# A change to a kernel

A Trainium2 kernel in raw Bass for eight cores. Each change is traced through the code before it is run; then its result is given, and at the end why.

## The inputs

The reference program's inputs, by name, type and shape, before any split over the cores:

~~~text
x: float32 [32, 512, 512]
cond_1024: float32 [32, 512]
mask_BxS_bk0: bool [32, 512]
L0_cond_ada_w: float32 [512, 1536]
L0_cond_ada_b: float32 [1536]
L0_cond_ssm_w1: float32 [512, 512]
L0_cond_ssm_b1: float32 [512]
L0_cond_ssm_w2: float32 [512, 512]
L0_cond_ssm_b2: float32 [512]
L0_cond_bwd_w1: float32 [512, 512]
L0_cond_bwd_b1: float32 [512]
L0_cond_bwd_w2: float32 [512, 512]
L0_cond_bwd_b2: float32 [512]
L0_cond_ffada_w: float32 [512, 1536]
L0_cond_ffada_b: float32 [1536]
L0_cond_ff_w1: float32 [512, 1024]
L0_cond_ff_b1: float32 [1024]
L0_cond_ff_w2: float32 [1024, 512]
L0_cond_ff_b2: float32 [512]
~~~

## The kernel

This version passes the check below. Parts that the changes do not touch are left out, as marked.

~~~python
from contextlib import ExitStack
import concourse.bass as bass
from concourse import mybir
F32 = mybir.dt.float32
BF16 = mybir.dt.bfloat16
F32R = mybir.dt.float32r
U32 = mybir.dt.uint32
I32 = mybir.dt.int32
ALU = mybir.AluOpType
ACT = mybir.ActivationFunctionType
AX = mybir.AxisListType
CORES = 8
P = 128
EPS = 1e-6
DMA = 16
CAP = 288
def build(nc, x, cond, mask, ada_w, ada_b, ssm_w1, ssm_b1, ssm_w2, ssm_b2, bwd_w1, bwd_b1, bwd_w2, bwd_b2,
          ffada_w, ffada_b, ff_w1, ff_b1, ff_w2, ff_b2, out):
    B, S, D = x.shape
    T = B * S
    C = T // P
    K = D // P
    J = 4
    W = J * P
    N = C // J
    LAST = N - 1
    PER = P // B
    HID = ff_w1.shape[1]
    M = HID // P
    HALF = M // 2
    G = 3
    SLOTS = G * P
    GROUP = [min(P, CAP - P * g) for g in range(G)]
# ... lines 34 to 39 stand in the diff
        def sb(name, shape, dt=F32):
            return ctx.enter_context(nc.sbuf_tensor(name, shape, dt))
        def sem(name):
            return ctx.enter_context(nc.semaphore(name))
        w1_hi, w1_lo = sb("w1_hi", [P, K, HID], F32R), sb("w1_lo", [P, K, HID], F32R)
        w2_hi, w2_lo = sb("w2_hi", [P, M, D], F32R), sb("w2_lo", [P, M, D], F32R)
        with nc.sbuf_tensor("early", [P, 2 * K * D + 2 * D + P], F32) as first:
# ... lines 47 to 50 left out
        xhat = sb("xhat", [P, J, D])
        x_sb = sb("x_sb", [P, 2 * J, D])
        raw = sb("raw", [P, 4, J, D])
        table_a, table_b = sb("table_a", [P, 4, D]), sb("table_b", [P, 4, D])
        scale_a, shift_a, gate_a, b2_a = [table_a[:, i, :] for i in range(4)]
        scale_b, shift_b, gate_b, gate_b2 = [table_b[:, i, :] for i in range(4)]
        with nc.sbuf_tensor("finding", [P, 4 * W], F32) as finding:
# ... lines 58 to 60 left out
        bias_rows = first[0:1, 2 * K * D:2 * K * D + 2 * D]
        biases = first[0:2 * M, 2 * K * D + 2 * D:2 * K * D + 2 * D + P]
# ... lines 63 to 65 left out
        finder = finding[0:J, 3 * SLOTS:3 * SLOTS + P]
# ... lines 67 to 69 left out
        upto, before, ones = halves[:, 0:P], halves[:, P:2 * P], halves[:, 2 * P:3 * P]
        cond_sb, silu_sb = whole[0:B, 0, :], whole[0:B, 1, :]
        siluT = sb("siluT", [P, K, P])
        ident = sb("ident", [P, P])[:, :]
        ones_row, one = sb("ones_row", [1, P]), sb("one", [P, 1])
        b1_all = sb("b1_all", [P, 2 * M])
        b1_b, b1_a = b1_all[:, 0:M], b1_all[:, M:2 * M]
        mask_u8 = sb("mask_u8", [P, C], mask.dtype)
        mask_bf, mask_f = sb("mask_bf", [P, C], BF16), sb("mask_f", [P, C])
        totals = sb("totals", [J, P], BF16)
        col_total, edges, col_no = sb("col_total", [J, 1]), sb("edges", [J, 2]), sb("col_no", [J, 1])
        tallies = sb("tallies", [P, 2], BF16)
        slot_of, place = sb("slot_of", [P, G]), sb("place", [P, G])
# ... lines 83 to 89 stand in the diff
        var_eps, minus_half, rstd = sb("var_eps", [P, J]), sb("minus_half", [P, J]), sb("rstd", [P, J])
        ps_o = [ctx.enter_context(nc.psum_tensor(f"ps_o{j}", [P, 512], F32)) for j in range(J)]
        ps_h = [ctx.enter_context(nc.psum_tensor(f"ps_h{i}", [P, 512], F32)) for i in range(2)]
        ps_x = [ctx.enter_context(nc.psum_tensor(f"ps_x{i}", [P, 512], F32)) for i in range(2)]
        norm_d = nc.dram_tensor("norm_rows", [P * J, D], F32).ap()
        ssm_d = nc.dram_tensor("ssm_rows", [CAP, D], F32).ap()
        mid_d = nc.dram_tensor("mid_rows", [T, D], F32).ap()
        x_cols = x.rearrange("b s d -> (b s) d").rearrange("(p c) d -> p c d", c=C)
        mid_cols = mid_d.rearrange("(p c) d -> p c d", c=C)
        out_cols = out.rearrange("b s d -> (b s) d").rearrange("(p c) d -> p c d", c=C)
        mask_in, cond_in, rows_in, b1_in, b2_in, ff_b2_in = (
            sem("mask_in"), sem("cond_in"), sem("rows_in"), sem("b1_in"), sem("b2_in"), sem("ff_b2_in"))
        x0_in = [sem(f"x0_in{i}") for i in range(2)]
        x_in = [sem(f"x_in{t}") for t in range(1, N)]
        early_in = [sem(f"early_in{i}") for i in range(4)]
        w1_in, w2_in = [sem(f"w1_in{i}") for i in range(3)], [sem(f"w2_in{i}") for i in range(2)]
        third_in, bias_in = [sem(f"third_in{i}") for i in range(4)], [sem(f"bias_in{i}") for i in range(4)]
        ssm_in = [sem(f"ssm_in{i}") for i in range(4)]
        xa_in, norm_stored = sem("xa_in"), sem("norm_stored")
        xc_in = [sem(f"xc_in{g}") for g in range(G)]
        rows_stored, over_in = sem("rows_stored"), [sem(f"over_in{j}") for j in range(J)]
        out_stored = [sem(f"out_stored{t}") for t in range(N)]
        consts_set, zeros_set, ident_ready, ones_ready = (
            sem("consts_set"), sem("zeros_set"), sem("ident_ready"), sem("ones_ready"))
        silu_done, cond_turned, siluT_ready, b1_turned, b1_ready = (
            sem("silu_done"), sem("cond_turned"), sem("siluT_ready"), sem("b1_turned"), sem("b1_ready"))
        first_done, table_b_set, mods_done, tables_ready, gate_b2_ready, b2_summed = (
            sem("first_done"), sem("table_b_set"), sem("mods_done"), sem("tables_ready"), sem("gate_b2_ready"),
            sem("b2_summed"))
        w1_hi_ready, w1_lo_ready, w2_hi_ready, w2_lo_ready = (
            sem("w1_hi_ready"), sem("w1_lo_ready"), sem("w2_hi_ready"), sem("w2_lo_ready"))
        ring_hi_ready, ring_lo_ready, ring_used = sem("ring_hi_ready"), sem("ring_lo_ready"), sem("ring_used")
        dve_step, waited = sem("dve_step"), sem("waited")
        mask_ready, totals_ps, totals_ready, ranks_ps, col_hot_ready, found_ps, tok_ready = (
            sem("mask_ready"), sem("totals_ps"), sem("totals_ready"), sem("ranks_ps"), sem("col_hot_ready"),
            sem("found_ps"), sem("tok_ready"))
        counts_ready, over_ready, over_zeroed, over_gated = (
# ... lines 127 to 133 stand in the diff
                self.mean_done = sem(f"{tag}_mean_done")
                self.var_ready = sem(f"{tag}_var_ready")
                self.rstd_ready = sem(f"{tag}_rstd_ready")
                self.scaled = sem(f"{tag}_scaled")
                self.xhat_ready = sem(f"{tag}_xhat_ready")
                self.x_turned = sem(f"{tag}_x_turned")
                self.y_hi_ready = sem(f"{tag}_y_hi_ready")
                self.y_lo_ready = sem(f"{tag}_y_lo_ready")
                self.h_summed = sem(f"{tag}_h_summed")
                self.h_hi_ready = sem(f"{tag}_h_hi_ready")
                self.h_lo_ready = sem(f"{tag}_h_lo_ready")
                self.o_summed = sem(f"{tag}_o_summed")
                self.biased = sem(f"{tag}_biased")
                self.gated = sem(f"{tag}_gated")
                self.out_ready = sem(f"{tag}_out_ready")
# ... lines 149 to 151 left out
        def wait_alone(eng, semaphore, value):
            eng.wait_ge(semaphore, value)
            eng.sem_inc(waited, 1)
        def x_tile(t):
            return x_sb[:, J * (t % 2):J * (t % 2) + J, :]
# ... lines 157 to 171 left out
        def ring_raw(i):
            part = [1, 2, 3, 0][i // HALF]
            if i < M:
                return raw[:, part, :, P * (i % HALF):P * (i % HALF) + P]
            return raw[:, part, i % HALF, :]
        xa, xc, over, ssm_rows = raw[:, 0, :, :], raw[:, 0, 0:G, :], raw[:, 1, :, :], raw[:, 2, 0:G, :]
# ... lines 178 to 185 stand in the diff
                             ).then_inc(early_in[i], DMA)
            def w1_columns(w):
                return w.rearrange("(k p) n -> p k n", p=P)
            def w2_rows(w):
                return w.rearrange("(m p) n -> p m n", p=P)
# ... lines 191 to 203 stand in the diff
                sp.dma_start(x_tile(t), x_cols[:, J * t:J * t + J, :]).then_inc(x_in[t - 1], DMA)
            load_x(1)
            sp.dma_start(b2_a, to_all(ssm_b2)).then_inc(b2_in, DMA)
            sp.dma_start(gate_b2, to_all(bwd_b2)).then_inc(b2_in, DMA)
            for i, (to, vec) in enumerate(((gate_b, ffada_b[2 * D:3 * D]), (scale_a, ada_b[D:2 * D]),
                                           (shift_a, ada_b[0:D]), (gate_a, ada_b[2 * D:3 * D]))):
                sp.dma_start(to, to_all(vec)).then_inc(bias_in[i], DMA)
            def load_third(i, w, c):
                sp.dma_start(raw[:, i, :, :], third(w, c)).then_inc(third_in[i], DMA)
            sp.wait_ge(w1_lo_ready, HALF)
# ... lines 214 to 216 left out
            sp.wait_ge(w2_lo_ready, HALF)
# ... lines 218 to 256 left out
            with sp.If(masked > CAP):
                sp.sem_inc(again, 1)
                for r, (first, second) in enumerate((((ssm_w1, bwd_w1), (ssm_w2, bwd_w2)),
# ... lines 260 to 267 left out
                    for t in range(N):
# ... lines 269 to 271 left out
                        of = mid_cols if r else x_cols
                        sp.dma_start(x_tile(0), of[:, J * t:J * t + J, :]).then_inc(again_in, DMA)
                        sp.wait_ge(g_.out_ready, J * s + J)
                        to = out_cols if r else mid_cols
                        sp.dma_start(to[:, J * t:J * t + J, :], x_tile(0)).then_inc(again_stored, DMA)
                sp.wait_ge(again_stored, DMA * 2 * N)
        @block.gpsimd
        def _(pool):
# ... lines 280 to 284 left out
            pool.wait_ge(zeros_set, 1)
            nc.gpsimd.affine_select(out=ident, in_=ident, compare_op=ALU.not_equal, fill=1.0, base=0,
                                    pattern=[[-1, P]], channel_multiplier=1).then_inc(ident_ready, 1)
            count_up(diff, [[1, P]], 0, -1)
# ... lines 289 to 294 stand in the diff
                    nc.gpsimd.tensor_tensor(out=rstd[:, first:end], in0=var_eps[:, first:end],
                                            in1=minus_half[:, first:end], op=ALU.pow).then_inc(pipe.rstd_ready, 1)
            power(b, 0)
            for m in range(M):
# ... lines 299 to 306 left out
            nc.gpsimd.tensor_tensor(b2_a, b2_a, gate_b2, ALU.add).then_inc(b2_summed, 1)
# ... lines 308 to 317 left out
            for i in range(2 * M):
                pool.wait_ge(ring_hi_ready, i + 1)
                if i < M:
                    to, cut = ring_w1(ring_lo, i), ring_w1(ring_hi, i)
                else:
                    to, cut = ring_lo[:, i % RING, :], ring_hi[:, i % RING, :]
                nc.gpsimd.tensor_tensor(to, ring_raw(i), cut.bitcast(F32), ALU.subtract).then_inc(ring_lo_ready, 1)
                if i == M:
                    nc.gpsimd.memset(over, 0.0).then_inc(over_zeroed, 1)
            wait_alone(pool, over_zeroed, 1)
            wait_alone(pool, over_ready, 1)
            wait_alone(pool, rows_stored, G * DMA)
            for j in range(J):
                nc.gpsimd.indirect_dma_start(
                    out=over[:, j, :], out_offset=None, in_=ssm_d[0:CAP, :],
                    in_offset=bass.IndirectOffsetOnAxis(ap=over_no[:, j:j + 1], axis=0),
                    bounds_check=CAP - 1, oob_is_err=False).then_inc(over_in[j], DMA)
            power(b, 3)
            masked = outside(pool)
            with pool.If(masked > CAP):
                for s in range(2 * N):
                    power(g_, s)
# ... lines 340 to 347 stand in the diff
            def cut(to, of):
                return nc.scalar.activation(to, of, ACT.Copy)
            def cut_w1(m):
                cut(w1_cut(w1_hi, m), raw_w1(m)).then_inc(w1_hi_ready, 1)
            def cut_w2(m):
                act.wait_ge(w2_in[m // HALF], DMA)
                cut(w2_hi[:, m, :], raw_w2(m)).then_inc(w2_hi_ready, 1)
            def cut_input(pipe, t, banks=(0, 1, 0, 1), of=ps_x, width=W):
                for k in range(K):
                    act.wait_ge(pipe.x_turned, K * t + k + 1)
                    cut(y_hi[:, k, 0:width], of[banks[k]][:, 0:width]).then_inc(pipe.y_hi_ready, 1)
            def cut_hidden(pipe, s, b1, func, width=W, between=lambda m: None):
                for m in range(M):
                    act.wait_ge(pipe.h_summed, M * s + m + 1)
                    if m >= 2:
                        act.wait_ge(pipe.h_lo_ready, M * s + m - 1)
                    summed = ps_h[m % 2][:, 0:width]
                    nc.scalar.activation(whole[:, m % 2, 0:width], summed, func, bias=b1[:, m:m + 1])
                    nc.scalar.activation(h_hi[:, m, 0:width], summed, func, bias=b1[:, m:m + 1]
# ... lines 367 to 378 stand in the diff
                for i in (2 * m, 2 * m + 1):
                    if i < HALF:
                        act.wait_ge(w1_in[2], DMA)
                        cut_w1(HALF + i)
                    elif i < HALF + M:
                        cut_w2(i - HALF)
            cut_hidden(b, 0, b1_b, ACT.Gelu_apprx_tanh, W, cut_weights)
            cut_input(b, 1)
            cut_hidden(b, 1, b1_b, ACT.Gelu_apprx_tanh)
            load_table(ACT.Gelu)
            def cut_ring(i):
# ... lines 390 to 397 stand in the diff
                cut_ring(i)
            cut_input(a, 0, (0, 1, 0, 1), ps_x, CAP)
            cut_hidden(a, 0, b1_a, ACT.Gelu, CAP, lambda m: cut_ring(m + RING))
            load_table(ACT.Gelu_apprx_tanh)
            cut_ring(M + RING)
            cut_ring(M + RING + 1)
            cut_ring(M + RING + 2)
            for k in range(K):
                act.wait_ge(b.x_turned, K * 2 + k + 1)
                cut(y_hi[:, k, :], ps_x[k % 2][:, :]).then_inc(b.y_hi_ready, 1)
# ... lines 408 to 429 left out
        def _(dve):
            steps = [0]
            def link(ins):
                steps[0] += 1
                ins.then_inc(dve_step, 1)
                dve.wait_ge(dve_step, steps[0])
# ... lines 436 to 438 left out
            def measure(pipe, t, tokens, arrived=None):
                def variance(first, end):
                    dve.wait_ge(pipe.mean_done, J * t + end)
                    nc.vector.tensor_scalar(var_eps[:, first:end], mean_var[:, first:end, 1], EPS, None, ALU.add
                                            ).then_inc(pipe.var_ready, 1)
                for j in range(J + 1):
                    if j < J:
                        if arrived:
                            dve.wait_ge(arrived[j], DMA)
                        nc.vector.bn_stats(stats[:, j, :], tokens[:, j, :]).then_inc(pipe.stats_done, 1)
                    if j:
                        dve.wait_ge(pipe.stats_done, J * t + j)
                        nc.vector.bn_aggr(mean_var[:, j - 1, :], stats[:, j - 1, :]).then_inc(pipe.mean_done, 1)
                    if j == J - 1:
                        variance(0, j)
                    if j == J:
                        variance(j - 1, j)
            def scale(pipe, t, tokens, to, by):
                dve.wait_ge(pipe.mean_done, J * t + J)
                for j in range(J):
                    nc.vector.scalar_tensor_tensor(out=to[:, j, :], in0=tokens[:, j, :], scalar=mean_var[:, j, 0:1],
                                                   in1=by, op0=ALU.subtract, op1=ALU.mult).then_inc(pipe.scaled, 1)
            def normal(pipe, t, to, plus):
                for j in range(J):
                    dve.wait_ge(pipe.rstd_ready, 2 * t + 1 + (j == J - 1))
                    dve.wait_ge(pipe.scaled, J * t + j + 1)
                    nc.vector.scalar_tensor_tensor(out=to[:, j, :], in0=to[:, j, :], scalar=rstd[:, j:j + 1],
                                                   in1=plus, op0=ALU.mult, op1=ALU.add).then_inc(pipe.xhat_ready, 1)
            def low_input(pipe, t, banks=(0, 1, 0, 1), of=ps_x, width=W):
                for k in range(K):
                    dve.wait_ge(pipe.y_hi_ready, K * t + k + 1)
                    nc.vector.tensor_tensor(y_lo[:, k, 0:width], of[banks[k]][:, 0:width],
                                            y_hi[:, k, 0:width].bitcast(F32), ALU.subtract
                                            ).then_inc(pipe.y_lo_ready, 1)
            def low_hidden(pipe, s, between=lambda m: None, width=W):
                for m in range(M):
                    dve.wait_ge(pipe.h_hi_ready, M * s + m + 1)
                    nc.vector.tensor_tensor(h_lo[:, m, 0:width], whole[:, m % 2, 0:width],
# ... lines 477 to 506 stand in the diff
                nc.vector.tensor_copy(mask_bf[:, :], mask_u8[:, :]).then_inc(mask_ready, 1)
                link(nc.vector.tensor_copy(mask_f[:, :], mask_u8[:, :]))
                nc.vector.tensor_scalar(unmasked[:, :], mask_f[:, C - J:C], -NOT_MASKED, NOT_MASKED, ALU.mult, ALU.add)
                nc.vector.tensor_scalar(upto, diff, 0.0, None, ALU.is_ge).then_inc(mask_ready, 1)
                nc.vector.tensor_scalar(before, diff, 0.0, None, ALU.is_gt).then_inc(mask_ready, 1)
                with nc.allow_low_precision("counts up to 16 are exact"):
                    nc.vector.tensor_reduce(tallies[:, 0:1], mask_f[:, 0:C - J], AX.X, ALU.add)
# ... lines 514 to 536 stand in the diff
                found = ps_x[0][:, 0:SLOTS].rearrange("p (g i) -> p g i", g=G)
                slots = slot_of[:, :].rearrange("p (g o) -> p g o", o=1)
                link(nc.vector.tensor_tensor(upto_slot, found[:, :, 0:P - 1], slots.to_broadcast([P, G, P - 1]),
                                             ALU.is_le))
                link(nc.vector.tensor_reduce(place[:, :], upto_slot, AX.X, ALU.add))
# ... lines 542 to 556 stand in the diff
                nc.vector.scalar_tensor_tensor(out=to, in0=summed, scalar=plus, in1=to, op0=ALU.add, op1=ALU.add
                                               ).then_inc(tables_ready, 1)
            def based(t):
                nc.vector.tensor_tensor(x_tile(t), x_tile(t), table_b[:, 3:4, :].to_broadcast([P, J, D]), ALU.add
                                        ).then_inc(b.biased, 1)
            def gate_sub(t, j, summed, part=slice(0, D)):
                nc.vector.tensor_tensor(summed, summed, gate_b[:, part], ALU.mult).then_inc(b.gated, 1)
            def add_sub(t, j, summed, part=slice(0, D), more=0):
                dve.wait_ge(b.gated, J * t + j + 1 + more)
                to = x_tile(t)[:, j, part]
                nc.vector.tensor_tensor(to, summed, to, ALU.add).then_inc(b.out_ready, 1)
            def gate_tile(t):
                dve.wait_ge(b.biased, t + 1)
                dve.wait_ge(b.o_summed, t + 1)
                for j in range(J):
                    gate_sub(t, j, ps_o[j][:, :])
# ... lines 573 to 591 stand in the diff
            scale(a, 0, xa, xa, scale_a)
            low_input(b, 1)
            normal(a, 0, xa, shift_a)
            gate_tile(0)
            low_hidden(b, 1)
            based(1)
            dve.wait_ge(x_in[1], DMA)
            measure(b, 2, x_tile(2))
            scale(b, 2, x_tile(2), xhat, scale_b)
            low_input(a, 0, (0, 1, 0, 1), ps_x, CAP)
            normal(b, 2, xhat, shift_b)
# ... lines 603 to 611 stand in the diff
            dve.wait_ge(b2_summed, 1)
            for g in range(G):
# ... lines 614 to 632 stand in the diff
            normal(b, 3, xhat, shift_b)
            based(2)
            low_input(b, 3)
            gate_tile(2)
# ... lines 637 to 648 left out
            with dve.If(masked > CAP):
                dve.wait_ge(again, 1)
                for r in range(2):
# ... lines 652 to 659 left out
                    for t in range(N):
# ... lines 661 to 669 left out
                        for j in range(J):
# ... lines 671 to 679 left out
                            else:
# ... lines 681 to 686 left out
                                nc.vector.scalar_tensor_tensor(
                                    out=tokens[:, j, :], in0=ps_o[j][:, :], scalar=mask_f[:, J * t + j:J * t + j + 1],
                                    in1=tokens[:, j, :], op0=ALU.mult, op1=ALU.add).then_inc(g_.out_ready, 1)
                dve.wait_ge(again_in, DMA)
        @block.tensor
        def _(pe):
            def idle_matmuls(n):
                for _ in range(n):
                    nc.tensor.matmul(ps_h[0][:, 0:P], ident, ident, start=True, stop=True)
            pe.wait_ge(ident_ready, 1)
            idle_matmuls(4)
            pe.wait_ge(silu_done, 1)
# ... lines 699 to 709 stand in the diff
                        pe.wait_ge(early_in[2 * i + k // 2], DMA)
                    last = nc.tensor.matmul(ps_x[i][:, :], siluT[:, k, :], early[:, i, k, :], start=False,
# ... lines 712 to 717 stand in the diff
                for k in range(K):
                    last = nc.tensor.transpose(ps_o[k][:, P * j:P * j + P], xhat[:, j, P * k:P * k + P], ident)
                    if j == J - 1:
                        last.then_inc(b.x_turned, 1)
            def modulation(i, to):
                pe.wait_ge(third_in[i], DMA)
                for k in range(K):
                    last = nc.tensor.matmul(to[:, :], siluT[:, k, :], raw[:, i, k, :], start=(k == 0),
                                            stop=(k == K - 1))
                last.then_inc(mods_done, 1)
            def turn_chunk(pipe, t, k):
                if k == 0:
                    pe.wait_ge(pipe.xhat_ready, J * t + J)
                if k >= 2:
                    pe.wait_ge(pipe.y_lo_ready, K * t + k - 1)
                for j in range(J):
                    last = nc.tensor.transpose(ps_x[k % 2][:, P * j:P * j + P], xhat[:, j, P * k:P * k + P], ident)
                last.then_inc(pipe.x_turned, 1)
# ... lines 736 to 745 left out
            def layer1(pipe, s, between=lambda m: None):
                for m in range(M):
                    if m >= 2:
                        pe.wait_ge(pipe.h_hi_ready, M * s + m - 1)
                    if pipe is b and s == 0:
                        pe.wait_ge(w1_lo_ready, m + 1)
                    for k in range(K):
                        if m == 0:
                            pe.wait_ge(pipe.y_lo_ready, K * s + k + 1)
                        cut_hi, cut_lo = w1_hi[:, k, P * m:P * m + P], w1_lo[:, k, P * m:P * m + P]
                        to, hi, lo = ps_h[m % 2][:, :], y_hi[:, k, :], y_lo[:, k, :]
                        nc.tensor.matmul(to, cut_hi, hi, start=(k == 0), stop=False)
                        nc.tensor.matmul(to, cut_hi, lo, start=False, stop=False)
                        last = nc.tensor.matmul(to, cut_lo, hi, start=False, stop=(k == K - 1))
                    last.then_inc(pipe.h_summed, 1)
                    between(m)
            def add_products(j, m, to, part=slice(0, D)):
                hi, lo = h_hi[:, m, P * j:P * j + P], h_lo[:, m, P * j:P * j + P]
# ... lines 764 to 770 stand in the diff
                    pe.wait_ge(pipe.h_lo_ready, M * s + m + 1)
                    for j in range(J):
# ... lines 773 to 811 stand in the diff
            for m in range(M):
                if m >= 2:
                    pe.wait_ge(a.h_hi_ready, m - 1)
                pe.wait_ge(ring_lo_ready, m + 1)
                cut_hi, cut_lo = ring_w1(ring_hi, m), ring_w1(ring_lo, m)
                for k in range(K):
                    if m == 0:
                        pe.wait_ge(a.y_lo_ready, k + 1)
                    to, hi, lo = ps_h[m % 2][:, 0:CAP], y_hi[:, k, 0:CAP], y_lo[:, k, 0:CAP]
                    nc.tensor.matmul(to, cut_hi[:, k, :], hi, start=(k == 0), stop=False)
# ... lines 822 to 830 stand in the diff
                cut_hi, cut_lo = ring_hi[:, (M + m) % RING, :], ring_lo[:, (M + m) % RING, :]
                for g in range(G):
                    n = GROUP[g]
                    hi, lo, to = h_hi[:, m, P * g:P * g + n], h_lo[:, m, P * g:P * g + n], ps_o[g][0:n, :]
                    nc.tensor.matmul(to, hi, cut_hi, start=(m == 0), stop=False)
                    nc.tensor.matmul(to, hi, cut_lo, start=False, stop=False)
                    last = nc.tensor.matmul(to, lo, cut_hi, start=False, stop=(m == M - 1))
                last.then_inc(a.o_summed if m == M - 1 else ring_used, 1)
                if m in TURN_AFTER:
# ... lines 840 to 846 stand in the diff
                for m in range(M):
                    if j == 0:
                        pe.wait_ge(b.h_lo_ready, M * LAST + m + 1)
                    last = add_products(j, m, ps_o[j][:, :])
# ... lines 851 to 870 left out
def kernel(**inputs):
# ... lines 872 to 874 left out
    x, mask = np.asarray(inputs['x']), np.asarray(inputs['mask_BxS_bk0'])
    rows, length, features = x.shape
# ... lines 877 to 891 left out
    for core in range(CORES):
# ... lines 893 to 895 left out
~~~

## The check

Each version is built for the chip and then run in the instruction-level simulator with its race detector on. The run must end, and the outputs must be finite and agree with the reference within bounds. A version can fail by a data race, a semaphore race, a deadlock, NaN or inf, wrong values, a read of memory that it has not written, or a refusal by the build. The simulator fills memory that was never written with NaN and refuses most reads of bytes that still belong to an earlier tile. The race detector takes semaphore waits and drains, with what follows from them, as order. Queue order serves between TensorE's matmuls and transposes, except in the row-tile case below; on another engine it does not order a compute instruction's write after an earlier compute instruction's read, whatever the distance. It also counts as data races, when nothing orders them, two engines on one PSUM bank and 32-partition quadrant, reads included; two matmuls from different row tiles of one tiling mode into one bank and quadrant; and two Pool instructions in which different Q7 cores both read or both write the same 16 partitions, the cores being counted from each operand's start partition. A wait on an engine's compute instruction covers its earlier compute instructions. Most reads of SBUF or PSUM bytes last written under another tensor's name are refused, padding included.

## Change 1, to the kernel above

~~~diff
--- before.py
+++ after.py
@@ -34,6 +34,8 @@
     RING = 3
     NOT_MASKED = float(4 * T)
     TURN_AFTER = [2, 3, 4, 5]
+    LATE_TURN_AFTER = [3, 4, 5, 6]
+    GATE_AFTER, ADD_AFTER = [0, 2, 4, 5], [1, 3, 4, 6]
     assert HID == 2 * D and K == HALF == J and C == N * J and P % B == 0 and SLOTS - P < CAP <= SLOTS <= W
     ctx = ExitStack()
     with ctx:
@@ -83,7 +85,7 @@
         tok_no = sb("tok_no", [P, G], U32)
         unmasked = sb("unmasked", [P, J])
         over_no = sb("over_no", [P, J], U32)
-        last_count = sb("last_count", [1, 1])
+        last_count, other_count = sb("last_count", [1, 1]), sb("other_count", [1, 1])
         counts = sb("counts", [1, 1], I32)
         spare = sb("spare", [P, 1])
         stats, mean_var = sb("stats", [P, J, 6]), sb("mean_var", [P, J, 2])
@@ -127,7 +129,7 @@
             sem("counts_ready"), sem("over_ready"), sem("over_zeroed"), sem("over_gated"))
         again, again_raw, again_hi, again_lo, again_in, again_stored = (
             sem("again"), sem("again_raw"), sem("again_hi"), sem("again_lo"), sem("again_in"), sem("again_stored"))
-        centred, x3_fixed = sem("centred"), sem("x3_fixed")
+        plus_one, x3_fixed = sem("plus_one"), sem("x3_fixed")
         class Pipe:
             def __init__(self, tag):
                 self.stats_done = sem(f"{tag}_stats_done")
@@ -178,8 +180,6 @@
         @block.sync
         def _(sp):
             sp.dma_start(bias_rows[0:1, :], ffada_b[0:2 * D].rearrange("(o d) -> o d", o=1)).then_inc(rows_in, DMA)
-            for i in range(2):
-                sp.dma_start(x_sb[:, 2 * i:2 * i + 2, :], x_cols[:, 2 * i:2 * i + 2, :]).then_inc(x0_in[i], DMA)
             for i in range(4):
                 c, k = (1, 0)[i // 2], K // 2 * (i % 2)
                 sp.dma_start(early[:, i // 2, k:k + K // 2, :], third(ffada_w, c)[:, k:k + K // 2, :]
@@ -191,13 +191,7 @@
             for i in range(2):
                 sp.dma_start(raw[:, 0, :, 2 * P * i:2 * P * i + 2 * P],
                              w1_columns(ff_w1[:, 2 * P * i:2 * P * i + 2 * P])).then_inc(w1_in[i], DMA)
-            with nc.allow_non_contiguous_dma(reason="rows of 512 bytes"):
-                sp.dma_start(biases[0:M, :], ff_b1.rearrange("(m p) -> m p", p=P)).then_inc(b1_in, DMA)
-                sp.dma_start(biases[M:M + HALF, :], ssm_b1.rearrange("(m p) -> m p", p=P)).then_inc(b1_in, DMA)
-                sp.dma_start(biases[M + HALF:2 * M, :], bwd_b1.rearrange("(m p) -> m p", p=P)).then_inc(b1_in, DMA)
             sp.dma_start(raw[:, 1, :, :], w1_columns(ff_w1[:, D:HID])).then_inc(w1_in[2], DMA)
-            sp.dma_start(mask_u8[:, :], mask.rearrange("b s -> (b s)").rearrange("(p c) -> p c", c=C)
-                         ).then_inc(mask_in, DMA)
             sp.dma_start(raw[:, 2, :, :], w2_rows(ff_w2[0:D, :])).then_inc(w2_in[0], DMA)
             sp.dma_start(raw[:, 3, :, :], w2_rows(ff_w2[D:HID, :])).then_inc(w2_in[1], DMA)
             def load_x(t):
@@ -289,6 +283,9 @@
             count_up(slot_no, [[1, SLOTS]], 0, 0)
             count_up(col_no[:, :], [[0, 1]], 0, 1)
             count_up(slot_of[:, :], [[P, G]], 0, 1)
+            pool.wait_ge(rows_in, DMA)
+            nc.gpsimd.tensor_scalar(bias_rows[0:1, D:2 * D], bias_rows[0:1, D:2 * D], 1.0, None, ALU.add
+                                    ).then_inc(plus_one, 1)
             def power(pipe, t):
                 for i, (first, end) in enumerate(((0, J - 1), (J - 1, J))):
                     pool.wait_ge(pipe.var_ready, 2 * t + i + 1)
@@ -340,8 +337,16 @@
         @block.scalar
         def _(act):
             act.dma_start(cond_sb, cond).then_inc(cond_in, DMA)
+            act.dma_start(mask_u8[:, :], mask.rearrange("b s -> (b s)").rearrange("(p c) -> p c", c=C)
+                          ).then_inc(mask_in, DMA)
+            for i in range(2):
+                act.dma_start(x_sb[:, 2 * i:2 * i + 2, :], x_cols[:, 2 * i:2 * i + 2, :]).then_inc(x0_in[i], DMA)
             act.wait_ge(cond_in, DMA)
             nc.scalar.activation(silu_sb, cond_sb, ACT.Silu).then_inc(silu_done, 1)
+            with nc.allow_non_contiguous_dma(reason="rows of 512 bytes"):
+                act.dma_start(biases[0:M, :], ff_b1.rearrange("(m p) -> m p", p=P)).then_inc(b1_in, DMA)
+                act.dma_start(biases[M:M + HALF, :], ssm_b1.rearrange("(m p) -> m p", p=P)).then_inc(b1_in, DMA)
+                act.dma_start(biases[M + HALF:2 * M, :], bwd_b1.rearrange("(m p) -> m p", p=P)).then_inc(b1_in, DMA)
             def load_table(func):
                 act.wait_ge(consts_set, 1)
                 nc.scalar.activation(spare[:, :], minus_half[:, 0:1], func)
@@ -367,12 +372,16 @@
                                          ).then_inc(pipe.h_hi_ready, 1)
                     between(m)
             load_table(ACT.Gelu_apprx_tanh)
-            for m in range(HALF):
-                act.wait_ge(w1_in[m // 2], DMA)
-                cut_w1(m)
+            act.wait_ge(w1_in[0], DMA)
+            cut_w1(0)
+            cut_w1(1)
             cut_input(b, 0, range(K), ps_o)
+            act.wait_ge(w1_in[1], DMA)
+            cut_w1(2)
+            cut_w1(3)
+            act.wait_ge(b.scaled, J)
+            cut(scale_b, ps_x[0][:, :]).then_inc(table_b_set, 1)
             act.wait_ge(b.xhat_ready, J)
-            nc.scalar.activation(scale_b, ps_x[0][:, :], ACT.Identity, bias=one[:, 0:1]).then_inc(table_b_set, 1)
             cut(shift_b, ps_x[1][:, :]).then_inc(table_b_set, 1)
             act.wait_ge(b1_ready, 1)
             def cut_weights(m):
@@ -390,8 +399,10 @@
                 act.wait_ge(ssm_in[i // HALF], DMA)
                 if i < RING:
                     act.wait_ge(tok_ready, 1)
+                elif i - RING < M:
+                    act.wait_ge(a.h_summed, i - RING + 1)
                 else:
-                    act.wait_ge(ring_used, i - RING + 1)
+                    act.wait_ge(ring_used, i - RING - M + 1)
                 to = ring_w1(ring_hi, i) if i < M else ring_hi[:, i % RING, :]
                 cut(to, ring_raw(i)).then_inc(ring_hi_ready, 1)
             for i in range(RING):
@@ -477,30 +488,6 @@
                                             h_hi[:, m, 0:width].bitcast(F32), ALU.subtract
                                             ).then_inc(pipe.h_lo_ready, 1)
                     between(m)
-            dve.wait_ge(cond_turned, 1)
-            nc.vector.tensor_copy(
-                siluT[:, :, :].rearrange("p k (b q) -> p (k b) q", q=PER),
-                ps_h[0][:, 0:K * B].rearrange("p (n o) -> p n o", o=1).to_broadcast([P, K * B, PER])
-            ).then_inc(siluT_ready, 1)
-            measure(b, 0, x_tile(0), [x0_in[j // 2] for j in range(J)])
-            for j in range(J):
-                dve.wait_ge(b.mean_done, j + 1)
-                dve.wait_ge(b.rstd_ready, 1 + (j == J - 1))
-                nc.vector.tensor_scalar(xhat[:, j, :], x_tile(0)[:, j, :], mean_var[:, j, 0:1], rstd[:, j:j + 1],
-                                        ALU.subtract, ALU.mult).then_inc(centred, 1)
-            dve.wait_ge(first_done, 1)
-            for j in range(J):
-                dve.wait_ge(centred, j + 1)
-                nc.vector.scalar_tensor_tensor(out=xhat[:, j, :], in0=ps_x[0][:, :], scalar=1.0, in1=xhat[:, j, :],
-                                               op0=ALU.add, op1=ALU.mult).then_inc(b.scaled, 1)
-            dve.wait_ge(first_done, 2)
-            for j in range(J):
-                dve.wait_ge(b.scaled, j + 1)
-                nc.vector.tensor_tensor(xhat[:, j, :], ps_x[1][:, :], xhat[:, j, :], ALU.add
-                                        ).then_inc(b.xhat_ready, 1)
-            dve.wait_ge(b1_turned, 1)
-            nc.vector.tensor_copy(b1_all[:, :], ps_h[1][:, 0:2 * M]).then_inc(b1_ready, 1)
-            low_input(b, 0, range(K), ps_o)
             def find_1():
                 dve.wait_ge(mask_in, DMA)
                 dve.wait_ge(consts_set, 5)
@@ -514,23 +501,23 @@
                     nc.vector.tensor_reduce(tallies[:, 1:2], mask_f[:, C - J:C], AX.X, ALU.add).then_inc(mask_ready, 1)
             def find_2():
                 dve.wait_ge(totals_ps, 1)
-                nc.vector.tensor_copy(totals[:, :], ps_x[0][0:J, 0:P]).then_inc(totals_ready, 1)
-                link(nc.vector.tensor_copy(col_total[:, :], ps_x[0][0:J, 0:1]))
-                nc.vector.tensor_copy(last_count[:, :], ps_x[1][0:1, P + 1:P + 2])
-                link(nc.vector.tensor_copy(spare[0:1, :], ps_x[1][0:1, P:P + 1]))
-                nc.vector.scalar_tensor_tensor(out=counts[0:1, 0:1], in0=spare[0:1, :], scalar=float(T),
+                nc.vector.tensor_copy(totals[:, :], ps_h[1][0:J, 0:P]).then_inc(totals_ready, 1)
+                link(nc.vector.tensor_copy(col_total[:, :], ps_h[1][0:J, 0:1]))
+                nc.vector.tensor_copy(last_count[:, :], ps_h[1][0:1, P + 1:P + 2])
+                link(nc.vector.tensor_copy(other_count[:, :], ps_h[1][0:1, P:P + 1]))
+                nc.vector.scalar_tensor_tensor(out=counts[0:1, 0:1], in0=other_count[:, :], scalar=float(T),
                                                in1=last_count[:, :], op0=ALU.mult, op1=ALU.add
                                                ).then_inc(counts_ready, 1)
             def find_3():
                 dve.wait_ge(ranks_ps, 1)
-                nc.vector.tensor_copy(finder[:, 0:P - 1], ps_x[0][0:J, P:2 * P - 1])
-                link(nc.vector.tensor_copy(edges[:, 1:2], ps_x[0][0:J, 2 * P - 1:2 * P]))
+                nc.vector.tensor_copy(finder[:, 0:P - 1], ps_h[1][0:J, 2 * P:3 * P - 1])
+                link(nc.vector.tensor_copy(edges[:, 1:2], ps_h[1][0:J, 3 * P - 1:3 * P]))
                 nc.vector.tensor_copy(finder[:, P - 1:P], col_no[:, :])
                 nc.vector.tensor_tensor(edges[:, 0:1], edges[:, 1:2], col_total[:, :], ALU.subtract)
                 link(nc.vector.tensor_scalar(in_col, slot_no, edges[:, 1:2], None, ALU.is_lt))
                 nc.vector.scalar_tensor_tensor(out=col_hot, in0=slot_no, scalar=edges[:, 0:1], in1=in_col,
                                                op0=ALU.is_ge, op1=ALU.mult).then_inc(col_hot_ready, 1)
-                nc.vector.tensor_tensor(over_no[:, :], ps_x[1][:, 0:J], unmasked[:, :], ALU.add
+                nc.vector.tensor_tensor(over_no[:, :], ps_h[1][:, 3 * P:3 * P + J], unmasked[:, :], ALU.add
                                         ).then_inc(over_ready, 1)
             def find_4():
                 dve.wait_ge(found_ps, 1)
@@ -542,15 +529,33 @@
                 nc.vector.scalar_tensor_tensor(out=tok_no[:, :], in0=place[:, :], scalar=float(J),
                                                in1=found[:, :, P - 1], op0=ALU.mult, op1=ALU.add
                                                ).then_inc(tok_ready, 1)
+            find_1()
+            dve.wait_ge(cond_turned, 1)
+            nc.vector.tensor_copy(
+                siluT[:, :, :].rearrange("p k (b q) -> p (k b) q", q=PER),
+                ps_h[0][:, 0:K * B].rearrange("p (n o) -> p n o", o=1).to_broadcast([P, K * B, PER])
+            ).then_inc(siluT_ready, 1)
+            find_2()
+            find_3()
+            measure(b, 0, x_tile(0), [x0_in[j // 2] for j in range(J)])
+            dve.wait_ge(first_done, 1)
+            scale(b, 0, x_tile(0), xhat, ps_x[0][:, :])
+            dve.wait_ge(first_done, 2)
+            normal(b, 0, xhat, ps_x[1][:, :])
+            dve.wait_ge(b1_turned, 1)
+            nc.vector.tensor_copy(b1_all[:, :], ps_h[1][:, 0:2 * M]).then_inc(b1_ready, 1)
+            low_input(b, 0, range(K), ps_o)
             def between_0(m):
-                if m == 0:
-                    find_1()
-                if m == 2:
-                    find_2()
+                if m == 1:
+                    find_4()
                 if m == 4:
-                    find_3()
+                    dve.wait_ge(x_in[0], DMA)
+                    measure(b, 1, x_tile(1))
+                if m == 5:
+                    dve.wait_ge(table_b_set, 2)
+                    scale(b, 1, x_tile(1), xhat, scale_b)
                 if m == 6:
-                    find_4()
+                    normal(b, 1, xhat, shift_b)
             def add_bias(i, to, summed, plus=0.0):
                 dve.wait_ge(bias_in[i], DMA)
                 dve.wait_ge(mods_done, i + 1)
@@ -573,19 +578,15 @@
                 for j in range(J):
                     add_sub(t, j, ps_o[j][:, :])
             low_hidden(b, 0, between_0)
-            dve.wait_ge(x_in[0], DMA)
-            measure(b, 1, x_tile(1))
-            add_bias(0, gate_b, ps_x[0][:, :])
-            scale(b, 1, x_tile(1), xhat, scale_b)
-            add_bias(1, scale_a, ps_x[1][:, :], 1.0)
-            normal(b, 1, xhat, shift_b)
-            add_bias(2, shift_a, ps_h[0][:, :])
+            add_bias(0, gate_b, ps_o[0][:, :])
+            add_bias(1, scale_a, ps_o[1][:, :], 1.0)
             dve.wait_ge(ff_b2_in, DMA)
             dve.wait_ge(tables_ready, 1)
             nc.vector.tensor_tensor(gate_b2, gate_b2, gate_b, ALU.mult).then_inc(gate_b2_ready, 1)
-            add_bias(3, gate_a, ps_h[1][:, :])
+            add_bias(2, shift_a, ps_x[0][:, :])
             dve.wait_ge(gate_b2_ready, 1)
             based(0)
+            add_bias(3, gate_a, ps_x[1][:, :])
             dve.wait_ge(xa_in, DMA)
             measure(a, 0, xa)
             dve.wait_ge(tables_ready, 3)
@@ -603,9 +604,10 @@
             dve.wait_ge(b.biased, 2)
             dve.wait_ge(b.o_summed, 2)
             def between_a(m):
-                if m < J:
-                    gate_sub(1, m, ps_o[m][:, :])
-                    add_sub(1, m, ps_o[m][:, :])
+                if m in GATE_AFTER:
+                    gate_sub(1, GATE_AFTER.index(m), ps_o[GATE_AFTER.index(m)][:, :])
+                if m in ADD_AFTER:
+                    add_sub(1, ADD_AFTER.index(m), ps_o[ADD_AFTER.index(m)][:, :])
             low_hidden(a, 0, between_a, CAP)
             low_input(b, 2)
             dve.wait_ge(a.o_summed, 1)
@@ -614,19 +616,28 @@
                 n = GROUP[g]
                 nc.vector.tensor_tensor(ssm_rows[0:n, g, :], ps_o[g][0:n, :], b2_a[0:n, :], ALU.add
                                         ).then_inc(a.out_ready, 1)
-            def add_ssm():
-                for j in range(J):
-                    dve.wait_ge(over_in[j], DMA)
-                nc.vector.tensor_tensor(over, over, table_a[:, 2:3, :].to_broadcast([P, J, D]), ALU.mult
-                                        ).then_inc(over_gated, 1)
-                dve.wait_ge(x_in[2], DMA)
-                dve.wait_ge(over_gated, 1)
-                nc.vector.tensor_tensor(x_tile(3), x_tile(3), over, ALU.add).then_inc(x3_fixed, 1)
-                dve.wait_ge(x3_fixed, 1)
+            def gate_over(j):
+                dve.wait_ge(over_in[j], DMA)
+                nc.vector.tensor_tensor(over[:, j, :], over[:, j, :], gate_a, ALU.mult).then_inc(over_gated, 1)
+            def add_over(j):
+                dve.wait_ge(over_gated, j + 1)
+                to = x_tile(3)[:, j, :]
+                nc.vector.tensor_tensor(to, to, over[:, j, :], ALU.add).then_inc(x3_fixed, 1)
             def between_2(m):
+                if m == 4:
+                    dve.wait_ge(x_in[2], DMA)
+                    gate_over(0)
+                    gate_over(1)
                 if m == 5:
-                    add_ssm()
+                    add_over(0)
+                    add_over(1)
+                    gate_over(2)
                 if m == 6:
+                    gate_over(3)
+                    add_over(2)
+                    add_over(3)
+                if m == 7:
+                    dve.wait_ge(x3_fixed, J)
                     measure(b, 3, x_tile(3))
             low_hidden(b, 2, between_2)
             scale(b, 3, x_tile(3), xhat, scale_b)
@@ -699,11 +710,22 @@
             for k in range(K):
                 last = nc.tensor.transpose(ps_h[0][:, B * k:B * k + B], silu_sb[:, P * k:P * k + P], ident[0:B, 0:B])
             last.then_inc(cond_turned, 1)
+            column = mask_bf[:, C - J:C]
+            pe.wait_ge(mask_ready, 4)
+            nc.tensor.matmul(ps_h[1][:, P:P + 2], ones, tallies[:, :], start=True, stop=True)
+            nc.tensor.matmul(ps_h[1][0:J, 0:P], column, ones, start=True, stop=True).then_inc(totals_ps, 1)
             pe.wait_ge(ones_ready, 1)
-            pe.wait_ge(rows_in, DMA)
+            pe.wait_ge(plus_one, 1)
             for i, part in enumerate((slice(D, 2 * D), slice(0, D))):
                 nc.tensor.matmul(ps_x[i][:, :], ones_row[0:1, :], bias_rows[0:1, part], start=True, stop=False)
             pe.wait_ge(siluT_ready, 1)
+            pe.wait_ge(counts_ready, 1)
+            nc.tensor.matmul(ps_h[1][0:J, 2 * P:3 * P], column, upto, start=True, stop=False)
+            nc.tensor.matmul(ps_h[1][0:J, 2 * P:3 * P], before[0:J, 0:J], totals[:, :], start=False, stop=True)
+            nc.tensor.matmul(ps_h[1][:, 3 * P:3 * P + J], before, column, start=True, stop=False)
+            nc.tensor.matmul(ps_h[1][:, 3 * P:3 * P + J], totals[:, :], before[0:J, 0:J], start=False, stop=True
+                             ).then_inc(ranks_ps, 1)
+            idle_matmuls(4)
             for i in range(2):
                 for k in range(K):
                     if k % 2 == 0:
@@ -712,6 +734,7 @@
                                             stop=(k == K - 1))
                 last.then_inc(first_done, 1)
             pe.wait_ge(b1_in, 3 * DMA)
+            pe.wait_ge(over_ready, 1)
             nc.tensor.transpose(ps_h[1][:, 0:2 * M], biases, ident[0:2 * M, 0:2 * M]).then_inc(b1_turned, 1)
             for j in range(J):
                 pe.wait_ge(b.xhat_ready, j + 1)
@@ -764,7 +787,7 @@
                 nc.tensor.matmul(to, hi, w2_hi[:, m, part], start=(m == 0), stop=False)
                 nc.tensor.matmul(to, hi, w2_lo[:, m, part], start=False, stop=False)
                 return nc.tensor.matmul(to, lo, w2_hi[:, m, part], start=False, stop=(m == M - 1))
-            def layer2(pipe, s, turn):
+            def layer2(pipe, s, turn, turn_after=TURN_AFTER):
                 for m in range(M):
                     if pipe is b and s == 0:
                         pe.wait_ge(w2_lo_ready, m + 1)
@@ -773,39 +796,28 @@
                         last = add_products(j, m, ps_o[j][:, :])
                     if m == M - 1:
                         last.then_inc(pipe.o_summed, 1)
-                    if m in TURN_AFTER:
-                        turn(TURN_AFTER.index(m))
+                    if m in turn_after:
+                        turn(turn_after.index(m))
             def find_slots(m):
-                column = mask_bf[:, C - J:C]
                 if m == 1:
-                    pe.wait_ge(mask_ready, 4)
                     pe.wait_ge(table_b_set, 2)
-                    nc.tensor.matmul(ps_x[1][:, P:P + 2], ones, tallies[:, :], start=True, stop=True)
-                    nc.tensor.matmul(ps_x[0][0:J, 0:P], column, ones, start=True, stop=True).then_inc(totals_ps, 1)
-                if m == 3:
-                    pe.wait_ge(counts_ready, 1)
-                    nc.tensor.matmul(ps_x[0][0:J, P:2 * P], column, upto, start=True, stop=False)
-                    nc.tensor.matmul(ps_x[0][0:J, P:2 * P], before[0:J, 0:J], totals[:, :], start=False, stop=True)
-                    nc.tensor.matmul(ps_x[1][:, 0:J], before, column, start=True, stop=False)
-                    nc.tensor.matmul(ps_x[1][:, 0:J], totals[:, :], before[0:J, 0:J], start=False, stop=True
-                                     ).then_inc(ranks_ps, 1)
-                if m == 5:
                     pe.wait_ge(col_hot_ready, 1)
                     for g in range(G):
                         last = nc.tensor.matmul(ps_x[0][:, P * g:P * g + P], col_hot[:, P * g:P * g + P], finder,
                                                 start=True, stop=True)
                     last.then_inc(found_ps, 1)
             layer1(b, 0, find_slots)
-            pe.wait_ge(over_ready, 1)
+            modulation(0, ps_o[0])
+            modulation(1, ps_o[1])
             pe.wait_ge(tok_ready, 1)
-            modulation(0, ps_x[0])
-            modulation(1, ps_x[1])
-            pe.wait_ge(b.h_hi_ready, M)
-            modulation(2, ps_h[0])
-            modulation(3, ps_h[1])
+            modulation(2, ps_x[0])
+            modulation(3, ps_x[1])
             pe.wait_ge(tables_ready, 2)
-            layer2(b, 0, lambda k: turn_chunk(b, 1, k))
-            pe.wait_ge(tables_ready, 4)
+            def turn_after_tables(k):
+                if k == 0:
+                    pe.wait_ge(tables_ready, 4)
+                turn_chunk(b, 1, k)
+            layer2(b, 0, turn_after_tables)
             layer1(b, 1)
             pe.wait_ge(b.out_ready, J)
             layer2(b, 1, turn_slots)
@@ -822,9 +834,7 @@
                     nc.tensor.matmul(to, cut_hi[:, k, :], lo, start=False, stop=False)
                     last = nc.tensor.matmul(to, cut_lo[:, k, :], hi, start=False, stop=(k == K - 1))
                 last.then_inc(a.h_summed, 1)
-                wait_alone(pe, a.h_summed, m + 1)
-                pe.sem_inc(ring_used, 1)
-            pe.wait_ge(b.out_ready, 2 * J)
+            pe.wait_ge(b.out_ready, J + G)
             for m in range(M):
                 pe.wait_ge(ring_lo_ready, M + m + 1)
                 pe.wait_ge(a.h_lo_ready, m + 1)
@@ -840,7 +850,7 @@
                     turn_chunk(b, 2, TURN_AFTER.index(m))
             layer1(b, 2)
             pe.wait_ge(a.out_ready, G)
-            layer2(b, 2, lambda k: turn_chunk(b, 3, k))
+            layer2(b, 2, lambda k: turn_chunk(b, 3, k), LATE_TURN_AFTER)
             layer1(b, 3)
             pe.wait_ge(b.out_ready, J * LAST)
             for j in range(J - 1):
~~~

### Trace

**Step 1. Hunks in order.** Sizes: K=J=HALF=4, M=8, D=512, HID=1024, G=3.
- Constants: LATE_TURN_AFTER, GATE_AFTER, ADD_AFTER.
- `other_count` added; semaphore `centred` becomes `plus_one`.
- SP loses the x0, bias and mask loads; ACT gains them.
- Pool adds 1.0 to `bias_rows[0:1, D:2*D]`.
- ACT: w1 cuts reordered; scale_b becomes a plain copy of ps_x[0]; `cut_ring` waits on a.h_summed, then ring_used.
- DVE: the find stages use ps_h[1] and come first; tile 0 uses `scale`/`normal`; tile 1's norm enters `between_0`; add_bias reads ps_o[0], ps_o[1], ps_x[0], ps_x[1]; `between_a` and the over additions are spread out.
- PE: counting matmuls move to the start; ring_used loses 8 increments; the out_ready wait becomes J+G; turns and modulations change banks and waits.

**Step 2. The rows plus one.** Pool waits `rows_in` at 16, adds in place, and increments plus_one. PE waits `plus_one`, so the unchanged half 0:D is also landed, because Pool waited for that DMA first. Pool touches SBUF only. ps_x[0] becomes 1+scale. `scale(b, 0, ..., ps_x[0])` gives (x-mean)(1+s), and `normal` multiplies by rstd and adds ps_x[1]. This is the old algebra, with one PSUM tensor input per instruction.

**Step 3. First counting matmuls.** Is `ones` written before PE reads it, given that `ones_ready` is waited later? PE waits `mask_ready` 4: mask_bf, upto, before, tallies[:,1]. DVE issued these after `consts_set` 5. The write of `ones` is in left-out lines. If it is on Pool before its count_ups, or at the head of DVE, this wait covers it; the printed text does not settle more. tallies[:,0] is an earlier DVE instruction and is covered.

**Step 4. ps_h[1].** PE writes columns 128:130 and 0:128, then totals_ps. DVE has find_1, the siluT copy from ps_h[0], then find_2 on ps_h[1]. PE writes ps_h[1] again after `counts_ready`, which comes after every find_2 read. Ranks occupy 256:384 and 384:388, within 512 columns. The PSUM page of the Trainium skill says a first_mm clears bits across the bank; each pair here is start=True directly followed by its start=False, so no open group is cut. find_3 waits ranks_ps; PE's bias transpose waits `over_ready`, the last find_3 instruction. `idle_matmuls(4)` writes ps_h[0], whose reader was covered by `siluT_ready`. layer1 m=1 rewrites ps_h[1] after y_lo_ready, issued after the b1 copy. No two engines meet in this bank.

**Step 5. Does the new start deadlock?** DVE find_1 needs the mask DMA and Pool constants. PE's transposes need silu_done and precede the mask wait, so cond_turned comes. siluT_ready follows, then counts_ready, ranks_ps, over_ready, first_done. Of DVE, PE waits only for things that it reaches in that order. `spare` would now meet ACT's load_table, but find_2 writes `other_count`, then reads it after `link`. That closes it.

**Step 6. ps_x.** ACT reads ps_x[0] after `b.scaled` J, when DVE's reads of it are complete; DVE may then read ps_x[1]. ACT reads ps_x[1] after xhat_ready 4. PE's found matmul waits `table_b_set` 2 before rewriting ps_x[0]. ACT gets there after w1 cuts 2 and 3, which depend only on DMA. find_4 runs at DVE m=1; PE issues found after layer1 m=1, which needs nothing later from DVE.

**Step 7. Tile 1 inside low_hidden(b,0).** At m=4 measure waits x_in[0]; bn_stats follows tile 0's waited mean_done, and mean_var's old readers are covered by `b.scaled` waits in normal. At m=5 xhat is rewritten after y_hi_ready, which follows all turns. At m=6 normal needs rstd_ready 4, from Pool. Could Pool be held behind w2 cuts? `cut_weights(5)` makes w2 cuts 6 and 7; ACT m=5 needs h_lo_ready 4, already issued at DVE m=3. So Pool can finish them. power(b,1)'s exact place is left out; no printed dependence makes a cycle.

**Step 8. Modulations.** ps_o[0] and ps_o[1] were last read by cut_input and low_input, covered by y_lo_ready 4 at layer1 m=0. ps_x[0] is rewritten after `tok_ready`. PE needs no DVE table step to finish all four. layer2 waits `tables_ready` 2, covering the ps_o reads; `turn_after_tables(0)` waits 4 before ps_x is written. tables_ready order is gate_b, scale_a, shift_a, gate_a, so DVE's wait for 3 still means shift_a. For ps_h, layer1(b,1) follows layer2's h_lo_ready 8, hence all ACT reads.

**Step 9. Ring.** i=3 waits a.h_summed 1: slot 0 was read by m=0. i=10 waits 8: slot 1, last used by m=7. i=11 waits ring_used 1: slot 2, i=8, used in layer2 m=0. i=15 waits 5, and 7 increments exist. Pool writes ring_lo behind ring_hi_ready, so it inherits the order. The removed wait_alone only supplied the earlier count.

**Step 10. between_a.** Gates at m=0,2,4,5; adds at 1,3,4,6. Index 2 gates and adds at m=4, with add_sub waiting gated 7. out_ready reaches 7 at m=4; the next matmuls use ps_o[0..2] only. ps_o[3] is in use by DVE until m=6. PE next writes it in layer2(b,2), after a.h_lo_ready 8 and a.out_ready 3, both issued after that add. Is this early wait short by one? The bank list says no.

**Step 11. Over rows.** m=4 gates 0,1; m=5 adds 0,1 and gates 2; m=6 gates 3, adds 2,3; m=7 waits x3_fixed 4 and measures. over_gated climbs in index order, so j+1 names the right gate. over_in and x_in[2] depend on work finished before low_hidden(b,2). `gate_a` is table_a index 2, as before.

**Step 12. Late turns.** Chunks after m=3..6; low_input(b,3) finishes before m=7's o_summed is needed by gate_tile(2). Chunks 2 and 3 wait y_lo_ready 13 and 14, from DVE's low_input, which depends only on earlier chunks.

**Step 13. Weighing.** No printed line yields a fault. The riskiest new access is PE rewriting ps_o after out_ready J+G; `ps_o[g]` with g<3 closes it, and a.h_lo_ready 8 covers bank 3. Next is `ones` before ones_ready, resting on consts_set 5 or DVE order, with its writer unseen. The forecast is a pass.

Verdict before the run: it passes the check (chance of passing: 83 in 100).

### Result

The version passed the check.

## Why change 1 passed

A near version failed with a data race:

~~~text
RaceCondition: Single-core race (core 0)
WRITE(spare) without proper synchronization with prior op WRITE(spare) which is Activation instruction #9, but this WRITE is only synchronized with Activation instructions through #5.
Prior Instruction I-367 : ACT Activation wait:S[consts_set]>=1 out=[dt.float32@spare_set:[[1, 128], [1, 1]]] in=[dt.float32@minus_half_set:[[4, 128], [1, 1]], 0, 1, 0] func=ActivationFunctionType.Gelu_apprx_tanh 
Current Instruction I-1021 : DVE TensorCopy out=[dt.float32@spare_set:[[1, 1], [1, 1]]] in=[dt.float32@ps_h1_set+128:[[512, 1], [1, 1]]]  update:S[dve_step]++1
~~~

From that version to this one:

~~~diff
--- before.py
+++ after.py
@@ -86,5 +86,5 @@
         unmasked = sb("unmasked", [P, J])
         over_no = sb("over_no", [P, J], U32)
-        last_count = sb("last_count", [1, 1])
+        last_count, other_count = sb("last_count", [1, 1]), sb("other_count", [1, 1])
         counts = sb("counts", [1, 1], I32)
         spare = sb("spare", [P, 1])
@@ -505,6 +505,6 @@
                 link(nc.vector.tensor_copy(col_total[:, :], ps_h[1][0:J, 0:1]))
                 nc.vector.tensor_copy(last_count[:, :], ps_h[1][0:1, P + 1:P + 2])
-                link(nc.vector.tensor_copy(spare[0:1, :], ps_h[1][0:1, P:P + 1]))
-                nc.vector.scalar_tensor_tensor(out=counts[0:1, 0:1], in0=spare[0:1, :], scalar=float(T),
+                link(nc.vector.tensor_copy(other_count[:, :], ps_h[1][0:1, P:P + 1]))
+                nc.vector.scalar_tensor_tensor(out=counts[0:1, 0:1], in0=other_count[:, :], scalar=float(T),
                                                in1=last_count[:, :], op0=ALU.mult, op1=ALU.add
                                                ).then_inc(counts_ready, 1)
~~~

The easiest place to break was the scratch cell `spare`. ACT's `load_table` writes it from `nc.scalar.activation(spare[:, :], minus_half[:, 0:1], func)` with no increment. The change moves `find_2()` ahead of `measure(b, 0, ...)`. By then the furthest that DVE has learnt of ACT's progress is through `cond_turned`, whose transposes wait `silu_done`.

The near version still copied `ps_h[1][0:1, P:P + 1]` into `spare[0:1, :]` there. Its message names the pair: the ACT activation into `spare` is #9, and DVE is synchronized only through #5. Counting ACT's printed DMAs and activations agrees: four DMAs, then silu as #5, three bias DMAs, then `load_table` as #9.

Here `link(nc.vector.tensor_copy(other_count[:, :], ps_h[1][0:1, P:P + 1]))` writes a cell that no printed ACT line touches, and `counts` reads it after the link.

In the starting kernel `spare` was safe. `find_2` ran at m == 2 of `low_hidden(b, 0, between_0)`, behind `h_hi_ready` waits on ACT instructions issued after `load_table`. The deciding rule is in the check and the message: only semaphore waits and drains order the two engines here, and a wait on an engine's compute instruction covers its earlier compute instructions.

On a chip. No chip run of this version is shown, and a pass in the simulator leaves that open.

The trace in hindsight. The forecast was right. Step 5 decided it: "`spare` would now meet ACT's load_table, but find_2 writes `other_count`", which is what the near run shows. Step 1 overstates one point: it says that the find stages use ps_h[1] and come first, but only `find_1`, `find_2` and `find_3` moved ahead; `find_4` still reads `ps_x[0]` and runs at m == 1 of `low_hidden(b, 0, between_0)`, as step 6 says. The recount agrees on ring waits of 1, 8, 1 and 5 with 7 `ring_used` increments, `out_ready` 7 at m=4, `over_gated` order, and `y_lo_ready` 13 and 14. Step 3 left open who writes `ones`, and step 7 left open where `power(b, 1)` stands; both rest on left-out lines. The pass settles in the simulator that neither races nor deadlocks. Step 13 ranked the `ps_o` rewrite as the riskiest access and omitted `spare`, though step 5 had closed it."}

To carry over. When a block moves earlier on one engine, list every scratch cell it shares with another engine, dummy outputs such as `spare` included, and find the wait that still covers the other engine's write at the new place.
